# A change to a kernel

A Trainium2 kernel in raw Bass. Each change is traced through the code before it is run; then its result is given, and at the end why.

## The inputs

From the reference program:

~~~python
kernel_name = 'mk_adj_seq_d4_adj_r2_c84df9'
~~~

The reference program's inputs, by name, type and shape:

~~~text
x: float32 [8, 1024, 256]
adj: float32 [8, 1024, 1024]
L0_gnn_fc_w: float32 [256, 256]
L0_gnn_fc_b: float32 [256]
L0_gnn_q_w: float32 [1, 256]
L0_gnn_q_b: float32 [1]
L0_gnn_k_w: float32 [1, 256]
L0_gnn_k_b: float32 [1]
L1_gnn_Wq: float32 [256, 256]
L1_gnn_bq: float32 [256]
L1_gnn_Wk: float32 [256, 256]
L1_gnn_bk: float32 [256]
L1_gnn_Wc: float32 [256, 256]
L1_gnn_gamma: float32 [256]
L1_gnn_beta: float32 [256]
L2_gnn_Wq: float32 [256, 256]
L2_gnn_bq: float32 [256]
L2_gnn_Wk: float32 [256, 256]
L2_gnn_bk: float32 [256]
L2_gnn_Wv: float32 [256, 256]
L2_gnn_bv: float32 [256]
L2_gnn_Wo: float32 [256, 256]
L2_gnn_bo: float32 [256]
L2_gnn_gamma: float32 [256]
L2_gnn_beta: float32 [256]
L3_gnn_Wq: float32 [256, 256]
L3_gnn_bq: float32 [256]
L3_gnn_Wk: float32 [256, 256]
L3_gnn_bk: float32 [256]
L3_gnn_Wv: float32 [256, 256]
L3_gnn_bv: float32 [256]
L3_gnn_Wo: float32 [256, 256]
L3_gnn_bo: float32 [256]
L3_gnn_g1: float32 [256]
L3_gnn_b1: float32 [256]
L3_gnn_g2: float32 [256]
L3_gnn_b2: float32 [256]
L3_gnn_Wf1: float32 [256, 1024]
L3_gnn_bf1: float32 [1024]
L3_gnn_Wf2: float32 [1024, 256]
L3_gnn_bf2: float32 [256]
~~~

## The kernel

This version passes the check below. Parts that the changes do not touch are left out, as marked.

~~~python
from contextlib import ExitStack
import concourse.bass as bass
from concourse import mybir
F32 = mybir.dt.float32
BF16 = mybir.dt.bfloat16
ACT = mybir.ActivationFunctionType
ALU = mybir.AluOpType
AX = mybir.AxisListType
P = 128
N = 1024
D = 256
T = N // P
C = D // P
HALF = 512
H = 8
DK = D // H
FF = 4 * D
F = FF // P
AUG = 3 * DK + 1
# ... lines 20 to 23 left out
EARLY_EXPS = (1, 2, 5, 6)
EARLY_MASKS = (3, 4, 6, 7)
EPS = 1e-5
AUG_DMAS = 6
# ... lines 28 to 45 stand in the diff
N_ACT = sum(o == "A" for _, _, o in UNITS)
N_DVE = N_LIN - N_ACT
LIN_BANKS = 4
def bank_of(name, i):
    return PLACE[(name, i)] % LIN_BANKS + (LIN_BANKS if name in UPPER else 0)
CONSTS = 8
NORM_ORDER = [(0, 0, 0), (0, 1, 0), (0, 2, 0), (0, 0, 1), (0, 1, 1), (0, 3, 0), (0, 2, 1), (0, 3, 1),
# ... lines 53 to 57 left out
START = 3
def emptied_before(name, i):
    at = PLACE[(name, i)]
    a = sum(o == "A" for _, _, o in UNITS[:at])
    return a, at - a
def build(nc, a, out):
    B = out.shape[0]
    with ExitStack() as ctx:
        def sb(name, shape, dt=F32):
            return ctx.enter_context(nc.sbuf_tensor(name, shape, dt))
        def sem(name):
            return ctx.enter_context(nc.semaphore(name))
        ps = ctx.enter_context(nc.psum_tensor("ps", [P, 8, HALF], F32))
        flat = ps[:, :, :].rearrange("p b n -> p (b n)")
        x_in = sb("x_in", [P, T, D])
        y = sb("y", [P, T, D])
        y_t = sb("y_t", [P, C, N])
        o_t = y_t
        values = sb("values", [P, T, D])
# ... lines 77 to 79 left out
        region_q = sb("region_q", [P, 4096])
        region_k = sb("region_k", [P, 4096])
        region_p = sb("region_p", [P, 4096])
        q_aug = region_q[:, :].bitcast(BF16).rearrange("p (h n) -> p h n", h=H)
        k_aug = region_k[:, :].bitcast(BF16).rearrange("p (h n) -> p h n", h=H)
# ... lines 85 to 95 stand in the diff
                  region_k[:, :].rearrange("p (f n) -> p f n", f=4)]
        fcw = region_q[:, 0:C * D].rearrange("p (c n) -> p c n", c=C)
        bias_rep = region_q[:, 1024:1024 + 3 * C * P].rearrange("p (s c n) -> p s c n", s=3, c=C)
        v_head = [sb(f"v_head{i}", [P, T, 2 * DK]) for i in range(2)]
        o_raw = [sb(f"o_raw{i}", [P, HALF]) for i in range(2)]
# ... lines 101 to 103 left out
        w = {n: sb(f"w_{n}", [P, C, D + (n == "fc")]) for n in
             ("fc", "q1", "k1", "c1", "q2", "k2", "v2", "o2", "q3", "k3", "v3", "o3")}
        wf1 = sb("wf1", [P, C, FF])
        wf2 = sb("wf2", [P, F, D])
        rows = {n: sb(f"r_{n}", [P, D]) for n in
                ("fc_b", "gamma1", "beta1", "bo2", "gamma2", "beta2", "bo3", "bf2")}
        cols = {n: sb(f"c_{n}", [P, C]) for n in
                ("q_w", "k_w", "fc_b", "bq1", "bk1", "bq2", "bk2", "bv2", "bq3", "bk3", "bv3", "g1", "b1", "g2", "b2")}
        bf1 = sb("bf1", [P, F])
        key_w = sb("key_w", [P, C, P])
        query_w = w["fc"][:, :, D]
        qk_b = sb("qk_b", [P, 2])
        qk_const = sb("qk_const", [P, 2])
# ... lines 117 to 121 left out
        q_n = sb("q_n", [P, T])
# ... lines 123 to 131 left out
        mean_var = sb("mean_var", [P, T, 2])
        var_eps = sb("var_eps", [P, T])
        minus_half = sb("minus_half", [P, T])
        rstd = sb("rstd", [P, T])
        neg_mean = sb("neg_mean", [P, T])
        shift = sb("shift", [P, T])
        weights_in = sem("weights_in")
        const_made = sem("const_made")
        ident_made = sem("ident_made")
# ... lines 141 to 146 stand in the diff
        dve_emptied = sem("dve_emptied")
        dve_step = sem("dve_step")
        pen_ready = sem("pen_ready")
# ... lines 150 to 163 left out
        ones_loaded = sem("ones_loaded")
        g_ready = sem("g_ready")
        e_ready = sem("e_ready")
        g3_ready = sem("g3_ready")
        nat_done = sem("nat_done")
        max_done = sem("max_done")
# ... lines 170 to 190 left out
        scaled = sem("scaled")
        shifted = sem("shifted")
        normal = sem("normal")
# ... lines 194 to 200 stand in the diff
                     (pv_done, 2 * H * T), (o_normal, 6), (inverted, 4), (residual, 3), (ff2_done, 4), (ff2_emptied, 4), (stored, 64)]
        per_graph += [(s, 32) for s in mask_loaded] + [(s, AUG_COUNT) for s in aug_loaded]
        per_graph += [(s, 16 * H) for s in max_row_in] + [(s, 64 * H) for s in o_moved]
        per_graph += [(s, T) for s in (pen_ready, mask_used, s_done, slack_done, leaky_done, y_ready, g_ready,
                                       e_ready, g3_ready)]
# ... lines 206 to 211 left out
        def att(b, layer, h, per, c):
            pair, k = h
            return (b * (2 * H) + pair * 2) * per + (layer * H + k) * per + c
# ... lines 215 to 225 left out
        def times(b, per):
            return b[0] * per + b[1] * per if isinstance(b, tuple) else b * per
        def wait_lin(eng, b, name, i):
            eng.wait_ge(lin_done, times(b, N_LIN) + PLACE[(name, i)] + 1)
        def wait_emptied(eng, b, name, i):
            na, nd = emptied_before(name, i)
            if UNITS[PLACE[(name, i)]][2] == "A":
                eng.wait_ge(act_emptied, times(b, N_ACT) + na + 1)
            else:
                eng.wait_ge(dve_emptied, times(b, N_DVE) + nd + 1)
        def wait_all_emptied(eng, b, name, n):
            na, nd = emptied_before(name, n - 1)
            last_a = UNITS[PLACE[(name, n - 1)]][2] == "A"
            eng.wait_ge(act_emptied, times(b, N_ACT) + na + last_a)
            eng.wait_ge(dve_emptied, times(b, N_DVE) + nd + (not last_a))
        weight_dmas = []
        block = ctx.enter_context(nc.Block())
        @block.sync
        def _(sp):
            def load(dst, src):
                sp.dma_start(dst, src).then_inc(weights_in, 16)
                weight_dmas.append(1)
            def tiled(name):
                return a[name].rearrange("(c p) n -> p c n", p=P)
            load(fcw, tiled("L0_gnn_fc_w"))
            for key, name in (("fc", "L0_fc_wT"), ("q1", "L1_gnn_Wq"), ("k1", "L1_gnn_Wk"), ("c1", "L1_gnn_Wc"),
                              ("q2", "L2_WqT"), ("k2", "L2_WkT"), ("v2", "L2_WvT"), ("o2", "L2_WoT"),
                              ("q3", "L3_gnn_Wq"), ("k3", "L3_gnn_Wk"), ("v3", "L3_gnn_Wv"), ("o3", "L3_gnn_Wo")):
                load(w[key][:, :, 0:D], tiled(name))
            load(wf1[:, :, :], tiled("L3_gnn_Wf1"))
            load(wf2[:, :, :], tiled("L3_gnn_Wf2"))
            for key, name in (("fc_b", "L0_gnn_fc_b"), ("gamma1", "L1_gnn_gamma"), ("beta1", "L1_gnn_beta"),
                              ("bo2", "L2_gnn_bo"), ("gamma2", "L2_gnn_gamma"),
                              ("beta2", "L2_gnn_beta"), ("bo3", "L3_gnn_bo"),
                              ("bf2", "L3_gnn_bf2")):
                load(rows[key][:, :], a[name].rearrange("(a n) -> a n", a=1).broadcast_to([P, D]))
            for key, name in (("q_w", "L0_gnn_q_w"), ("k_w", "L0_gnn_k_w"), ("fc_b", "L0_gnn_fc_b"), ("bq1", "L1_gnn_bq"), ("bk1", "L1_gnn_bk"),
                              ("bq2", "L2_gnn_bq"), ("bk2", "L2_gnn_bk"), ("bv2", "L2_gnn_bv"),
                              ("bq3", "L3_gnn_bq"), ("bv3", "L3_gnn_bv"),
                              ("bk3", "L3_gnn_bk"), ("g1", "L3_gnn_g1"), ("b1", "L3_gnn_b1"),
                              ("g2", "L3_gnn_g2"), ("b2", "L3_gnn_b2")):
                load(cols[key][:, :], a[name + "_columns"])
            load(bf1[:, :], a["L3_gnn_bf1_columns"])
            load(qk_b[:, 0:1], a["L0_gnn_q_b"].rearrange("(a n) -> a n", a=1).broadcast_to([P, 1]))
            load(qk_b[:, 1:2], a["L0_gnn_k_b"].rearrange("(a n) -> a n", a=1).broadcast_to([P, 1]))
            sp.wait_ge(const_made, CONSTS)
            def load_x(at):
                sp.dma_start(x_in[:, :, :], a["x"][at].rearrange("(t p) d -> p t d", p=P)).then_inc(x_loaded, 16)
            def load_adjacency(at, t):
                sp.dma_start(mask[:, t, :], a["adj"][at, t * P:(t + 1) * P, :]).then_inc(mask_loaded[t], 16)
            def graph(b, last):
# ... lines 277 to 282 stand in the diff
                    def max_row(h):
                        if h >= 2:
                            sp.wait_ge(max_row_in[h % 2], max_rows_in(b, layer, (0, h), h % 2))
                            sp.sem_inc(passed, 1)
                        sp.wait_ge(rows_taken, att(b, layer, (0, h), 1, 1))
                        sp.dma_start(q_aug[AUG - 1:AUG, h, :], max_rows[h % 2][:, :]).then_inc(max_row_in[h % 2], 16)
                    for g in range(C):
                        wait_emptied(sp, b, "k" + "23"[layer] + "." + str(g), 1)
# ... lines 291 to 299 left out
                    for h in range(4, H):
                        sp.wait_ge(aug_loaded[h], b * AUG_COUNT + 16 * AUG_DMAS * (layer + 1))
                    sp.sem_inc(passed, 1)
                    for h in range(H):
                        if h + 2 < H:
                            max_row(h + 2)
                        sp.wait_ge(o_out, att(b, layer, (0, h), 1, 1))
                        r, g = DK * (h % 4), h // 4
                        for c in range(2):
                            cut = slice(c * HALF, (c + 1) * HALF)
# ... lines 310 to 318 stand in the diff
                for g in range(4):
                    sp.wait_ge(ff2_emptied, b * 4 + g + 1)
                    sp.dma_start(out[b - 1].rearrange("(t p) d -> p t d", p=P)[:, 2 * g:2 * g + 2, :],
                                 y[:, 2 * g:2 * g + 2, :]).then_inc(stored, 16)
            load_x(0)
            for t in range(T):
                load_adjacency(0, t)
            with sp.Fori(1, B) as b:
                graph(b, False)
            graph(B, True)
            sp.wait_ge(stored, B * 64 + 64)
        @block.tensor
        def _(pe):
            pe.wait_ge(weights_in, 16 * len(weight_dmas))
            for c in range(C):
                for o in range(C):
                    nc.tensor.matmul(ps[:, 0, c:c + 1], fcw[:, o, c * P:(c + 1) * P], cols["k_w"][:, o:o + 1],
                                     start=(o == 0), stop=(o == C - 1))
                for o in range(C):
                    nc.tensor.matmul(ps[:, 1, c:c + 1], fcw[:, o, c * P:(c + 1) * P], cols["q_w"][:, o:o + 1],
                                     start=(o == 0), stop=(o == C - 1))
            pe.wait_ge(setup_dve, 1 + 3 * C)
# ... lines 341 to 344 left out
            for i, key in enumerate(("o2", "o3")):
                for c in range(C):
                    last = nc.tensor.matmul(ps[:, 4 + i, 0:D], bias_rep[:, 1 + i, c, :], w[key][:, c, :],
                                            start=(c == 0), stop=(c == C - 1))
            last.then_inc(setup_mm, 1)
            pe.wait_ge(setup_dve, 1 + 3 * C + C + 2)
            pe.wait_ge(const_made, CONSTS)
            def turn(name, i, group):
                bank = free_bank(name, i)
                for j in range(4):
                    t = 4 * (i // 2) + j
                    last = nc.tensor.transpose(ps[:, bank, j * P:(j + 1) * P],
# ... lines 357 to 369 stand in the diff
                    t = 2 * i + j
                    for c in range(tiles):
                        last = nc.tensor.matmul(ps[:, bank, j * D:(j + 1) * D], lhs(c, t), rhs[:, c, :],
                                                start=(c == 0), stop=(c == tiles - 1))
                last.then_inc(ff2_done if name == "ff2" else lin_done, 1)
            def features_by(name, i, weight, half, m):
                bank = free_bank(name, i)
                for c in range(C):
                    last = nc.tensor.matmul(ps[:, bank, :], weight[:, c, m * P:(m + 1) * P],
# ... lines 379 to 395 left out
            def y_tile(c, t):
                return y_t[:, c, t * P:(t + 1) * P]
            def attend(b, layer, t):
                base = b * 2 * T + layer * T
                if t < T:
# ... lines 401 to 403 left out
                    for k in range(T):
                        last = nc.tensor.transpose(flat[:, 4 * HALF + k * P:4 * HALF + (k + 1) * P],
                                                   scores[:, t % 3, k * P:(k + 1) * P], ident[:, :])
                    last.then_inc(t_done, 1)
                if t > 0:
                    pe.wait_ge(t_act, base + t)
                    pe.wait_ge(t_dve, base + t)
                    if layer or t > 2:
# ... lines 412 to 418 stand in the diff
                    rows_now = t == 2 and (scores_two_ahead or i == 0)
                    if rows_now:
                        pe.wait_ge(exp_done, att(b, layer, h, 2 * T, 2 * t))
# ... lines 422 to 439 left out
            def scores_for_maximum(b, layer, h, t, wait=True):
                if wait:
                    pe.wait_ge(max_done, att(b, layer, h, T, t - 1))
                for c in range(2):
                    last = nc.tensor.matmul(ps[:, 2 * (t % 2) + c, :], q_aug[0:AUG - 1, number(h), t * P:(t + 1) * P],
# ... lines 445 to 451 left out
            def with_values(b, layer, h, i, t):
# ... lines 453 to 459 left out
                for c in range(2):
                    last = nc.tensor.matmul(ps[64 * c:64 * c + 64, 6 + i, :], v_head[i][:, t, :],
# ... lines 462 to 466 left out
            def heads(b, layer, v):
# ... lines 468 to 485 left out
                pe.sem_inc(passed, 1)
# ... lines 487 to 489 left out
                for h in range(H - 2, H):
                    head(b, layer, (0, h), h % 2, False)
# ... lines 492 to 519 stand in the diff
                    pe.wait_ge(av_taken, b * 2 * T + (i // 2 + 1) * (T // 2))
                    turn("y1_t", i, y)
                wait_all_emptied(pe, b, "y1_t", 4)
                for name in ("q1", "k1"):
# ... lines 524 to 528 left out
                for t in range(T + 2):
                    if t < T:
                        if t >= 2:
                            pe.wait_ge(s_ready, b * 2 * T + T + t - 1)
                        for n in range(2):
                            for c in range(C):
                                last = nc.tensor.matmul(ps[:, 2 * (t % 2) + n, :], q_t[:, c, t * P:(t + 1) * P],
# ... lines 536 to 545 left out
                for layer, (group, ready, base) in enumerate(((y, y_ready, b * T), (x_hat, normal, b * 2 * T))):
# ... lines 547 to 554 left out
                        for name in ("q" + n, "k" + n):
                            features_by(name + ".0", half, w[name], half, 0)
                    for name in ("q" + n, "k" + n):
# ... lines 558 to 564 stand in the diff
                        turn("h_t", i, x_hat)
                    for i in (2 * half, 2 * half + 1):
# ... lines 567 to 579 stand in the diff
        @block.scalar
        def _(act):
            def empty_copy(b, name, i, dst):
                wait_lin(act, b, name, i)
                nc.scalar.copy(dst, ps[:, bank_of(name, i), :]).then_inc(act_emptied, 1)
            def empty(b, name, i, dst, func=ACT.Identity, bias=0.0, scale=1.0):
                wait_lin(act, b, name, i)
                nc.scalar.activation(dst, ps[:, bank_of(name, i), :], func, bias=bias,
                                     scale=scale).then_inc(act_emptied, 1)
            def empty_turn(b, name, half):
                dst = y_t[:, 0, half * HALF:(half + 1) * HALF]
# ... lines 591 to 628 left out
            def layer0(b, steps):
                for t in steps:
                    if t < T:
                        act.wait_ge(s_ready, times(b, 2 * T) + t + 1)
                        nc.scalar.activation(slack[:, t % 2, :], scores[:, t % 3, :], ACT.Identity,
                                             bias=slack_q[:, t:t + 1], scale=0.01).then_inc(slack_done, 1)
                    if 0 < t <= T:
                        u = t - 1
                        act.wait_ge(leaky_done, times(b, T) + u + 1)
                        nc.scalar.activation(scores[:, u % 3, :], scores[:, u % 3, :], ACT.Exp,
# ... lines 639 to 650 stand in the diff
                for half in range(2):
                    empty_copy(b, "y1_t", 2 * half, y_t[:, 0, half * HALF:(half + 1) * HALF])
                for name, dst, bias in (("q1", q_t, "bq1"), ("k1", k_t, "bk1")):
# ... lines 654 to 665 left out
                for layer in range(2):
# ... lines 667 to 669 left out
                    for u, (g, q_or_k, half) in enumerate(PART_UNITS):
# ... lines 671 to 674 left out
                        nc.scalar.activation(parts[g][:, 2 * q_or_k, half * HALF:(half + 1) * HALF],
                                             ps[:, bank_of(f"{name}.{g}", half), :], ACT.Identity,
                                             bias=cols["b" + name][:, g:g + 1]).then_inc(hi_ready, 1)
# ... lines 678 to 685 left out
                    for h in range(H - 2, H):
                        head(b, layer, (0, h), h % 2, final=h == H - 1,
                             exps=EARLY_EXPS if layer == 0 and h == H - 1 else ())
                    take_sums(b, layer, (0, H - 1), 1)
# ... lines 690 to 696 stand in the diff
                                last = nc.scalar.activation((y, x_hat)[k][:, t, :], y[:, t, :], ACT.Identity,
                                                            bias=shift[:, t:t + 1], scale=rstd[:, t:t + 1])
                                if k == 1:
# ... lines 700 to 705 stand in the diff
                    half, f = i // F, i % F
                    if i == F:
                        empty_turn(b, "h_t", 1)
# ... lines 709 to 716 stand in the diff
        @block.vector
        def _(dve):
            graph = [0]
# ... lines 720 to 722 left out
            def then(ins):
                steps[0] += 1
                ins.then_inc(dve_step, 1)
                dve.wait_ge(dve_step, body[0] * DVE_STEPS + steps[0])
            def row(name, n):
                return rows[name][:, :].rearrange("p (a d) -> p a d", a=1).broadcast_to([P, n, D])
            def unit(name, i):
                wait_lin(dve, graph[0], name, i)
                return ps[:, bank_of(name, i), :]
            def empty_turn(name, half):
                dst = y_t[:, 1, half * HALF:(half + 1) * HALF]
# ... lines 734 to 791 left out
            def maximum(b, layer, h, i, t):
                dve.wait_ge(nat_done, att(b, layer, h, T, t + 1))
                nc.vector.tensor_reduce(row_max[i][:, t:t + 1], flat[:, (t % 2) * N:(t % 2 + 1) * N], AX.X, ALU.max)\
                  .then_inc(max_done, 1)
            def cast_maxima(b, layer, h, i):
                dve.wait_ge(max_done, att(b, layer, h, T, T))
                nc.vector.tensor_copy(row_max_bf[i][:, :], row_max[i][:, :]).then_inc(max_cast, 1)
            nc.vector.memset(ones[:, :], 1.0).then_inc(setup_dve, 1)
            nc.vector.memset(minus_one[:, :], -1.0).then_inc(const_made, 1)
            for i in range(2):
                last = nc.vector.memset(v_head[i][:, :, :], 1.0)
            last.then_inc(const_made, 1)
            nc.vector.memset(minus_ones[:, :], -1.0).then_inc(const_made, 1)
            nc.vector.memset(minus_half[:, :], -0.5).then_inc(const_made, 1)
            dve.wait_ge(setup_dve, 1)
            dve.wait_ge(weights_in, 16 * len(weight_dmas))
            for i, key in enumerate(("fc_b", "bv2", "bv3")):
                for c in range(C):
                    nc.vector.tensor_scalar(bias_rep[:, i, c, :], ones[:, :], cols[key][:, c:c + 1], None, ALU.mult)\
                      .then_inc(setup_dve, 1)
            dve.wait_ge(setup_mm, 1)
            for c in range(C):
                nc.vector.tensor_scalar(key_w[:, c, :], ones[:, :], ps[:, 0, c:c + 1], None, ALU.mult)\
                  .then_inc(setup_dve, 1)
            nc.vector.tensor_copy(query_w, ps[:, 1, 0:C]).then_inc(setup_dve, 1)
            for i in range(2):
                last = nc.vector.tensor_tensor(qk_const[:, i:i + 1], ps[:, 2 + i, 0:1], qk_b[:, i:i + 1], ALU.add)
            last.then_inc(setup_dve, 1)
            for i, key in enumerate(("bo2", "bo3")):
                nc.vector.tensor_tensor(rows[key][:, :], rows[key][:, :], ps[:, 4 + i, 0:D], ALU.add)\
                  .then_inc(const_made, 1)
            dve.wait_ge(const_made, CONSTS)
            def layer0(b, steps):
                for t in steps:
                    if t < T:
# ... lines 827 to 833 stand in the diff
                                                            ALU.mult, ALU.max))
                        nc.vector.tensor_scalar(neg_top[:, t:t + 1], top[:, t:t + 1], -1.0, None, ALU.mult)\
                          .then_inc(s_ready, 1)
                    if 0 < t <= T:
                        u = t - 1
                        s = scores[:, u % 3, :]
                        dve.wait_ge(slack_done, times(b, T) + u + 1)
                        nc.vector.scalar_tensor_tensor(s, s, q_n[:, u:u + 1], slack[:, u % 2, :], ALU.add, ALU.max)\
                          .then_inc(leaky_done, 1)
                    if START - 1 < t <= T + 1:
                        copy_probs(b, 0, t - 2)
                    if t > 2:
                        u = t - 3
                        then(nc.vector.reciprocal(rden[:, u:u + 1], denom[:, u:u + 1]))
# ... lines 848 to 866 stand in the diff
                graph[0] = body[0] = b
                steps[0] = norms[0] = 0
                copy_probs(b, 0, 0)
                layer0(b, range(START, T + 3))
                for half in range(2):
                    nc.vector.tensor_copy(y_t[:, 1, half * HALF:(half + 1) * HALF], unit("y1_t", 2 * half + 1))\
                      .then_inc(dve_emptied, 1)
# ... lines 874 to 911 left out
                        then(nc.vector.tensor_tensor(y[:, u, :], y[:, u, :], rows["gamma1"][:, :], ALU.mult))
                        nc.vector.tensor_tensor(y[:, u, :], y[:, u, :], rows["beta1"][:, :], ALU.add).then_inc(y_ready, 1)
                for layer in range(2):
# ... lines 915 to 963 left out
                    for at, i, k in NORM_ORDER:
# ... lines 965 to 969 left out
                        if (layer, k) != (0, 1):
                            nc.vector.tensor_tensor(part, unit("o" + n, i).rearrange("p (t d) -> p t d", t=2),
                                                    part, ALU.add).then_inc(dve_emptied, 1)
# ... lines 973 to 976 left out
                        if layer == 0 and (i, k) in SCALED_AFTER:
                            u = SCALED_AFTER[(i, k)]
                            part = y[:, 2 * u:2 * u + 2, :]
                            dve.wait_ge(normal_y, b * 4 + u + 1)
                            nc.vector.tensor_tensor(part, part, row("gamma2", 2), ALU.mult).then_inc(scaled, 1)
# ... lines 982 to 995 stand in the diff
            whole(B, True)
        @block.gpsimd
        def _(pool):
            for s, per in per_graph:
                pool.sem_inc(s, per)
# ... lines 1001 to 1003 left out
            for m in (ident, ident_bf):
                nc.gpsimd.affine_select(out=m[:, :], in_=m[:, :], compare_op=ALU.not_equal, fill=1.0, base=0,
                                        pattern=[[-1, P]], channel_multiplier=1).then_inc(const_made, 1)
# ... lines 1007 to 1019 left out
            def inverse_deviation(b, tiles):
# ... lines 1021 to 1026 left out
                else:
                    power.then_inc(power_done, 1)
                    pool.wait_ge(power_done, b * len(NORM_ORDER) + norms[0] - T)
                    nc.gpsimd.tensor_tensor(shift[:, cut], neg_mean[:, cut], rstd[:, cut], ALU.mult)\
                      .then_inc(rstd_ready, 1)
            def penalties(b, tiles):
                for t in tiles:
                    pool.wait_ge(mask_loaded[t], times(b, 32) + 16)
                    if t >= 3:
                        pool.wait_ge(t_done, times(b, 2 * T) + t - 2)
                    elif t == 0:
                        pool.wait_ge(pv_done, times(b, 2 * H * T))
# ... lines 1039 to 1044 stand in the diff
                for t in range(T):
                    inverse_deviation(b, range(t, t + 1))
                for layer in range(2):
                    wait_all_emptied(pool, b, ("v2", "v3")[layer], 4)
                    copy_values(b, layer, FIRST, 0)
                    nc.gpsimd.tensor_tensor(y[:, :, :], y[:, :, :],
                                            rows[("bo2", "bo3")[layer]][:, :].rearrange("p (a d) -> p a d", a=1)
                                            .broadcast_to([P, T, D]), ALU.add).then_inc(residual, 1)
# ... lines 1053 to 1066 left out
                    for at, i, k in NORM_ORDER:
                        if at == layer:
                            inverse_deviation(b, range(2 * i, 2 * i + 2))
                            if layer == 0 and (i, k) in SCALED_AFTER:
# ... lines 1071 to 1073 left out
                                nc.gpsimd.tensor_tensor(part, part,
                                                        rows["beta2"][:, :].rearrange("p (a d) -> p a d", a=1)
                                                        .broadcast_to([P, 2, D]), ALU.add).then_inc(shifted, 1)
                pool.wait_ge(normal, b * 2 * T + 2 * T)
                nc.gpsimd.tensor_tensor(y[:, :, :], y[:, :, :],
                                        rows["bf2"][:, :].rearrange("p (a d) -> p a d", a=1)
# ... lines 1080 to 1086 stand in the diff
LAYOUTS = {"L0_fc_wT": "L0_gnn_fc_w", "L2_WqT": "L2_gnn_Wq", "L2_WkT": "L2_gnn_Wk", "L2_WvT": "L2_gnn_Wv",
           "L2_WoT": "L2_gnn_Wo"}
COLUMNS = ("L0_gnn_q_w", "L0_gnn_k_w", "L0_gnn_fc_b", "L1_gnn_bq", "L1_gnn_bk", "L2_gnn_bq", "L2_gnn_bk", "L2_gnn_bv",
           "L3_gnn_bq", "L3_gnn_bk", "L3_gnn_bv", "L3_gnn_g1", "L3_gnn_b1", "L3_gnn_g2", "L3_gnn_b2", "L3_gnn_bf1")
# ... lines 1091 to 1111 left out
~~~

## The check

Each version is built for the chip and then run in the instruction-level simulator with its race detector on. The run must end, and the outputs must be finite and agree with the reference within bounds. A version can fail by a data race, a semaphore race, a deadlock, NaN or inf, wrong values, a read of memory that it has not written, or a refusal by the build. The simulator fills memory that was never written with NaN and refuses most reads of bytes that still belong to an earlier tile.

## Change 1, to the kernel above

~~~diff
--- before.py
+++ after.py
@@ -28,18 +28,18 @@
 AUG_COUNT = 16 * 2 * AUG_DMAS
 LOWEST = -3.0e38
 LINEAR = [
-    ("x_t", range(4), "AD"), ("key0", range(2), "A"), ("proj0", range(8), "D"),
     ("y1_t", range(4), "AD"), ("q1", range(4), "AD"), ("k1", range(4), "AD"), ("v1", range(4), "AD"),
     ("y2_t", range(2), "AD"), ("q2.0", range(1), "D"), ("k2.0", range(1), "D"),
     ("y2_t", range(2, 4), "AD"), ("q2.0", range(1, 2), "D"), ("k2.0", range(1, 2), "D"),
-    ("q2.1", range(2), "D"), ("k2.1", range(2), "D"), ("v2", range(4), "A"), ("o2", range(4), "D"),
+    ("q2.1", range(2), "D"), ("k2.1", range(2), "D"), ("v2", range(4), "A"),
+    ("x_t", range(4), "A"), ("key0", range(2), "A"), ("o2", range(4), "D"), ("proj0", range(8), "A"),
     ("y3_t", range(2), "AD"), ("q3.0", range(1), "D"), ("k3.0", range(1), "D"),
     ("y3_t", range(2, 4), "AD"), ("q3.0", range(1, 2), "D"), ("k3.0", range(1, 2), "D"),
     ("q3.1", range(2), "D"), ("k3.1", range(2), "D"), ("v3", range(4), "A"), ("o3", range(4), "D"),
     ("h_t", range(2), "AD"), ("ff1", range(8), "A"), ("h_t", range(2, 4), "AD"), ("ff1", range(8, 16), "A"),
 ]
 PART_UNITS = [(0, 0, 0), (0, 1, 0), (0, 0, 1), (0, 1, 1), (1, 0, 0), (1, 0, 1), (1, 1, 0), (1, 1, 1)]
-UPPER = ("q2.1", "k2.1", "v2", "q3.1", "k3.1", "v3")
+UPPER = ("proj0", "q2.1", "k2.1", "v2", "q3.1", "k3.1", "v3")
 UNITS = [(name, i, owners[i % len(owners)]) for name, units, owners in LINEAR for i in units]
 PLACE = {(name, i): at for at, (name, i, _) in enumerate(UNITS)}
 N_LIN = len(UNITS)
@@ -85,11 +85,13 @@
         probs = region_p[:, :].rearrange("p (r n) -> p r n", r=RING)
         parts = [region_p[:, 0:2 * N].bitcast(BF16).rearrange("p (s n) -> p s n", s=4),
                  sums_t[:, :, :].rearrange("p c n -> p (c n)").bitcast(BF16).rearrange("p (s n) -> p s n", s=4)]
-        mask_exp = x_in[:, :, :].rearrange("p (s t) d -> p s (t d)", s=2)
+        mask_exp = sb("mask_exp", [P, 2, N])
+        values0 = sb("values0", [P, T, D])
+        key_row = sb("key_row", [P, N])
         q_t = region_q[:, 0:C * N].rearrange("p (c n) -> p c n", c=C)
         k_t = region_q[:, C * N:2 * C * N].rearrange("p (c n) -> p c n", c=C)
         scores = region_p[:, 0:3 * N].rearrange("p (r n) -> p r n", r=3)
-        key_row = region_p[:, 3 * N:4 * N]
+        x_t = region_k[:, 0:C * N].rearrange("p (c n) -> p c n", c=C)
         slack = sums_t
         probs_t = region_k[:, 0:2 * N].rearrange("p (r t q) -> p r t q", r=2, t=T)
         hidden = [region_q[:, :].rearrange("p (f n) -> p f n", f=4),
@@ -141,6 +143,7 @@
         setup_mm = sem("setup_mm")
         setup_dve = sem("setup_dve")
         x_loaded = sem("x_loaded")
+        x_biased = sem("x_biased")
         mask_loaded = [sem(f"mask_loaded{t}") for t in range(T)]
         lin_done = sem("lin_done")
         act_emptied = sem("act_emptied")
@@ -194,7 +197,8 @@
         ff2_done = sem("ff2_done")
         ff2_emptied = sem("ff2_emptied")
         stored = sem("stored")
-        per_graph = [(x_loaded, 16), (ones_loaded, 16), (lin_done, N_LIN), (act_emptied, N_ACT), (dve_emptied, N_DVE),
+        per_graph = [(x_loaded, 16), (ones_loaded, 16), (lin_done, PLACE[("x_t", 0)]),
+                     (act_emptied, emptied_before("x_t", 0)[0]), (x_biased, 1), (dve_emptied, N_DVE),
                      (dve_step, DVE_STEPS - DVE_STEPS_START), (hi_ready, 8 * C), (nat_done, 2 * H * T),
                      (max_done, 2 * H * T), (st_done, 2 * H * 2 * T), (exp_done, 2 * H * 2 * T),
                      (masked_dve, 2 * H * len(DVE_TILES)), (masked_pool, 2 * H * len(POOL_TILES)),
@@ -277,6 +281,7 @@
                 for t in range(T):
                     sp.wait_ge(mask_used, b * T + t + 1)
                     sp.dma_start(mask[:, t, :], a["adj_t"][b - 1, t * P:(t + 1) * P, :]).then_inc(mask_loaded[t], 16)
+                load_x(b - 1 if last else b)
                 sp.wait_ge(y_ready, b * T + T)
                 sp.dma_start(k_aug[AUG - 1:AUG, :, :], minus_one[:, :]).then_inc(ones_loaded, 16)
                 for layer in range(2):
@@ -310,9 +315,6 @@
                             for dst, at in ((o_t, 2 * DK * c), (sums_t, 2 * DK * c + DK)):
                                 sp.dma_start(dst[r:r + DK, g, cut], o_raw[h % 2][at:at + DK, :])\
                                   .then_inc(o_moved[h % 2], 16)
-                    if layer == 0 and not last:
-                        sp.wait_ge(g3_ready, b * T + T)
-                        load_x(b)
                 if not last:
                     for t in range(T):
                         load_adjacency(b, t)
@@ -357,13 +359,14 @@
                                                group[:, t, (i % 2) * P:(i % 2 + 1) * P], ident[:, :])
                 last.then_inc(lin_done, 1)
             def free_bank(name, i):
-                at = PLACE[(name, i)]
-                if at < LIN_BANKS:
-                    pe.wait_ge(act_emptied, times(graph[0], N_ACT))
-                    pe.wait_ge(dve_emptied, times(graph[0], N_DVE))
-                else:
-                    wait_emptied(pe, graph[0], *UNITS[at - LIN_BANKS][:2])
-                return bank_of(name, i)
+                bank = bank_of(name, i)
+                for before, j, _ in reversed(UNITS[:PLACE[(name, i)]]):
+                    if bank_of(before, j) == bank:
+                        wait_emptied(pe, graph[0], before, j)
+                        return bank
+                pe.wait_ge(act_emptied, times(graph[0], N_ACT))
+                pe.wait_ge(dve_emptied, times(graph[0], N_DVE))
+                return bank
             def nodes_by(name, i, lhs, rhs, tiles):
                 bank = 4 + i if name == "ff2" else free_bank(name, i)
                 for j in range(2):
@@ -412,7 +415,7 @@
                         pe.wait_ge(av_taken, base + t - 2)
                     for k in range(T):
                         last = nc.tensor.matmul(ps[:, 6 + (t - 1) % 2, 0:D], probs_t[:, (t - 1) % 2, k, :],
-                                                values[:, k, :], start=(k == 0), stop=(k == T - 1))
+                                                (values0, values)[layer][:, k, :], start=(k == 0), stop=(k == T - 1))
                     last.then_inc(av_done, 1)
             def head(b, layer, h, i, scores_two_ahead, first=False):
                 for t in range(T):
@@ -492,28 +495,29 @@
                 for t in range(T - LAG, T):
                     with_values(b, layer, (0, H - 1), 1, t)
             graph = [0]
-            def start(b):
+            def next_keys(b):
                 graph[0] = b
-                pe.wait_ge(x_loaded, times(b, 16) + 16)
+                pe.wait_ge(x_loaded, b * 16 + 32)
                 for i in range(4):
                     turn("x_t", i, x_in)
                 wait_all_emptied(pe, b, "x_t", 4)
                 for i in range(2):
                     bank = free_bank("key0", i)
                     for c in range(C):
-                        last = nc.tensor.matmul(ps[:, bank, :], key_w[:, c, :], y_t[:, c, i * HALF:(i + 1) * HALF],
+                        last = nc.tensor.matmul(ps[:, bank, :], key_w[:, c, :], x_t[:, c, i * HALF:(i + 1) * HALF],
                                                 start=(c == 0), stop=(c == C - 1))
                     last.then_inc(lin_done, 1)
+            def next_values(b):
                 for t in range(T):
                     bank = free_bank("proj0", t)
                     for c in range(C):
-                        last = nc.tensor.matmul(ps[:, bank, 0:D + 1], y_tile(c, t), w["fc"][:, c, :],
+                        last = nc.tensor.matmul(ps[:, bank, 0:D + 1], x_t[:, c, t * P:(t + 1) * P], w["fc"][:, c, :],
                                                 start=(c == 0), stop=(c == C - 1))
                     last.then_inc(lin_done, 1)
             def whole(b, final):
                 graph[0] = b
                 pe.wait_ge(ff2_emptied, b * 4)
-                wait_all_emptied(pe, b, "proj0", T)
+                wait_all_emptied(pe, (b, -1), "proj0", T)
                 for t in range(T + 1):
                     attend(b, 0, t)
                 for i in range(4):
@@ -558,7 +562,12 @@
                         for half in range(2):
                             features_by(name + ".1", half, w[name], half, 1)
                     heads(b, layer, "v" + n)
+                    if layer == 0:
+                        pe.wait_ge(max_done, att(b, 0, (0, H), T, 0))
+                        next_keys(b)
                     output_products(b, layer, "o" + n)
+                    if layer == 0:
+                        next_values(b)
                 for half in range(2):
                     pe.wait_ge(normal, b * 2 * T + T + (half + 1) * (T // 2))
                     for i in (2 * half, 2 * half + 1):
@@ -567,13 +576,15 @@
                         wait_emptied(pe, b, "h_t", i)
                     for f in range(F):
                         features_by("ff1", half * F + f, wf1, half, f)
-                if not final:
-                    start((b, 1))
-                    graph[0] = b
                 for i in range(4):
                     wait_emptied(pe, b, "ff1", (i // 2 + 1) * F - 1)
                     nodes_by("ff2", i, lambda f, t: hidden[f // 4][:, f % 4, t * P:(t + 1) * P], wf2, F)
-            start(1)
+            next_keys(0)
+            wait_all_emptied(pe, 0, "key0", 2)
+            pe.sem_inc(lin_done, PLACE[("proj0", 0)] - PLACE[("key0", 1)] - 1)
+            next_values(0)
+            wait_lin(pe, 0, "proj0", T - 1)
+            pe.sem_inc(lin_done, N_LIN - PLACE[("proj0", T - 1)] - 1)
             with pe.Fori(1, B) as b:
                 whole(b, False)
             whole(B, True)
@@ -639,12 +650,18 @@
                                              bias=neg_top[:, u:u + 1], accum_out=denom[:, u:u + 1]).then_inc(p_ready, 1)
                     if t > START - 1:
                         copy_probs(b, 0, t - 2)
-            def start(b):
-                for half in range(2):
-                    empty_copy(b, "x_t", 2 * half, y_t[:, 0, half * HALF:(half + 1) * HALF])
+            def next_keys(b):
+                for i in range(4):
+                    empty_copy(b, "x_t", i, x_t[:, i % 2, i // 2 * HALF:(i // 2 + 1) * HALF])
                 for i in range(2):
                     empty(b, "key0", i, key_row[:, i * HALF:(i + 1) * HALF], bias=qk_const[:, 1:2])
-                layer0(b, range(START))
+            def next_values(b, tiles):
+                for t in tiles:
+                    wait_lin(act, b, "proj0", t)
+                    bank = bank_of("proj0", t)
+                    nc.scalar.copy(values0[:, t, :], ps[:, bank, 0:D])
+                    nc.scalar.activation(q_n[:, t:t + 1], ps[:, bank, D:D + 1], ACT.Identity,
+                                         bias=qk_const[:, 0:1]).then_inc(act_emptied, 1)
             def whole(b, final):
                 copy_probs(b, 0, 0)
                 layer0(b, range(START, T + 2))
@@ -690,7 +707,9 @@
                     if layer == 0:
                         for t in range(len(EARLY_EXPS), T):
                             adjacency_exp(b, t)
-                    for at, i, k in NORM_ORDER:
+                            if t == len(EARLY_EXPS) + 1:
+                                next_keys(b)
+                    for place, (at, i, k) in enumerate(NORM_ORDER):
                         if at == layer:
                             act.wait_ge(rstd_ready, norm_count(b, layer, i, k))
                             for t in (2 * i, 2 * i + 1):
@@ -700,6 +719,8 @@
                                     last.then_inc(normal, 1)
                             if k == 0:
                                 last.then_inc(normal_y, 1)
+                            if place < T // 2:
+                                next_values(b, range(2 * place, 2 * place + 2))
                             if (i, k) == (2, 1):
                                 empty_turn(b, ("y3_t", "h_t")[layer], 0)
                 for i in range(2 * F):
@@ -709,8 +730,12 @@
                     empty(b, "ff1", i, hidden[f // 4][:, f % 4, half * HALF:(half + 1) * HALF], ACT.Gelu,
                           bias=bf1[:, f:f + 1])
                 if not final:
-                    start((b, 1))
-            start(1)
+                    layer0((b, 1), range(START))
+            next_keys(0)
+            next_values(0, range(T))
+            wait_emptied(act, 0, "proj0", T - 1)
+            act.sem_inc(act_emptied, N_ACT - emptied_before("proj0", T - 1)[0] - 1)
+            layer0(1, range(START))
             with act.Fori(1, B) as b:
                 whole(b, False)
             whole(B, True)
@@ -827,7 +852,7 @@
                         s = scores[:, t % 3, :]
                         dve.wait_ge(pen_ready, times(b, T) + t + 1)
                         dve.sem_inc(passed, 1)
-                        then(nc.vector.tensor_tensor_reduce(s, s, key_row, 1.0, LOWEST, ALU.add, ALU.max,
+                        then(nc.vector.tensor_tensor_reduce(s, s, key_row[:, :], 1.0, LOWEST, ALU.add, ALU.max,
                                                             top[:, t:t + 1]))
                         then(nc.vector.tensor_scalar(top2[:, t:t + 1], top[:, t:t + 1], q_n[:, t:t + 1], None, ALU.add))
                         then(nc.vector.scalar_tensor_tensor(top[:, t:t + 1], top2[:, t:t + 1], 0.01, top2[:, t:t + 1],
@@ -848,19 +873,11 @@
                         dve.wait_ge(av_done, b * 2 * T + u + 1)
                         if u == 0:
                             dve.wait_ge(stored, b * 64)
+                            dve.wait_ge(x_biased, b + 1)
                         nc.vector.scalar_tensor_tensor(y[:, u, :], ps[:, 6 + u % 2, 0:D], rden[:, u:u + 1],
                                                        x_in[:, u, :], ALU.mult, ALU.add).then_inc(av_taken, 1)
-            def start(b):
-                graph[0] = b
-                for half in range(2):
-                    nc.vector.tensor_copy(y_t[:, 1, half * HALF:(half + 1) * HALF], unit("x_t", 2 * half + 1))\
-                      .then_inc(dve_emptied, 1)
-                for t in range(T):
-                    sums = unit("proj0", t)
-                    nc.vector.tensor_tensor(values[:, t, :], sums[:, 0:D], rows["fc_b"][:, :], ALU.add)
-                    nc.vector.tensor_scalar(q_n[:, t:t + 1], sums[:, D:D + 1], qk_const[:, 0:1], None, ALU.add)\
-                      .then_inc(dve_emptied, 1)
-                wait_all_emptied(dve, b, "proj0", T)
+            def start(b, before):
+                wait_all_emptied(dve, before, "proj0", T)
                 then(nc.vector.tensor_scalar(slack_q[:, :], q_n[:, :], 0.01, None, ALU.mult))
                 layer0(b, range(START))
             def whole(b, final):
@@ -982,14 +999,14 @@
                 for half in range(2):
                     empty_turn("h_t", half)
                 if not final:
-                    start((b, 1))
+                    start((b, 1), b)
                 dve.wait_ge(residual, b * 3 + 3)
                 for i in range(4):
                     dve.wait_ge(ff2_done, b * 4 + i + 1)
                     nc.vector.tensor_tensor(y[:, 2 * i:2 * i + 2, :], ps[:, 4 + i, :].rearrange("p (t d) -> p t d", t=2),
                                             y[:, 2 * i:2 * i + 2, :], ALU.add).then_inc(ff2_emptied, 1)
                 assert final or steps[0] == DVE_STEPS, steps[0]
-            start(1)
+            start(1, 0)
             assert steps[0] == DVE_STEPS, steps[0]
             with dve.Fori(1, B) as b:
                 whole(b, False)
@@ -1039,6 +1056,11 @@
                     pool.sem_inc(passed, 1)
                     nc.gpsimd.tensor_scalar(scores[:, t % 3, :], mask[:, t, :], -1.0, 1e9, ALU.add, ALU.mult)\
                       .then_inc(pen_ready, 1)
+            def add_bias(b, before):
+                wait_lin(pool, before, "x_t", 3)
+                nc.gpsimd.tensor_tensor(x_in[:, :, :], x_in[:, :, :],
+                                        rows["fc_b"][:, :].rearrange("p (a d) -> p a d", a=1)
+                                        .broadcast_to([P, T, D]), ALU.add).then_inc(x_biased, 1)
             def whole(b, final):
                 norms[0] = 0
                 penalties(b, range(3, T))
@@ -1080,7 +1102,9 @@
                                         .broadcast_to([P, T, D]), ALU.add).then_inc(residual, 1)
                 if not final:
                     penalties((b, 1), range(3))
+                    add_bias((b, 1), b)
             penalties(1, range(3))
+            add_bias(1, 0)
             with pool.Fori(1, B) as b:
                 whole(b, False)
             whole(B, True)
~~~

### Trace

**Step 1. The diff, hunk by hunk.**
- `LINEAR`/`UPPER`: `x_t`, `key0` and `proj0` move from the head to the middle, all owned by ACT. `proj0` goes to banks 4-7.
- Buffers: `mask_exp`, `values0` and `key_row` become tensors of their own (8 + 8 + 4 KiB). New `x_t` = `region_k[:, 0:C * N]`.
- New semaphore `x_biased`; `per_graph` starting values of `lin_done` and `act_emptied` change.
- SP: `load_x` moves from after layer 0's heads (behind `g3_ready`) to after the `mask_used` loop.
- PE: `free_bank` searches backwards; `attend` reads `values0` for layer 0; `start` splits into `next_keys` and `next_values`, called around `output_products` of layer 0; there is a new prologue with `sem_inc`.
- ACT: `next_keys`, `next_values`, `layer0((b, 1), ...)`, and a prologue.
- DVE: `key_row[:, :]`; a wait on `x_biased`; `start` loses the copies.
- Pool: `add_bias` on `x_in`.

**Step 2. Places and banks.**
`y1_t` 0-3, `q1` 4-7, `k1` 8-11, `v1` 12-15, the first layer-2 group 16-23, `q2.1` 24-25, `k2.1` 26-27, `v2` 28-31, `x_t` 32-35, `key0` 36-37, `o2` 38-41, `proj0` 42-49, `y3_t` from 50, `v3` 62-65, `o3` 66-69, and the rest up to 89. `N_LIN` = 90. `x_t` takes banks 0-3, `key0` 0-1, `o2` 2,3,0,1 and `proj0` 6,7,4,5,6,7,4,5. `proj0` 4 searches back to `proj0` 0 in bank 6. `x_t` 0 searches back to `y2_t` 2 at place 20, bank 0. Natural scores used banks 0-3 since then, so PE first waits `max_done >= att(b, 0, (0, H), T, 0)`, which is every layer-0 maximum. That covers banks 0-3.

**Step 3. Do banks 4-7 have readers left when `proj0` starts?**
Bank 6 held a PV product of the last heads. PE issues `next_values` after `output_products`, which needs `o_t`, moved out of `o_raw`. Its own wait is in left-out lines, but the product cannot be right without it. `v2` shifts from banks 6,7,4,5 to 4,5,6,7. The waits in `heads` are left out and this is not settled here; both layers share that code.

**Step 4. Semaphore values in the prologue.**
`lin_done` starts at 32. `x_t` and `key0` bring it to 38. PE waits `wait_all_emptied(pe, 0, "key0", 2)`, so the increments have landed, then adds 42 - 37 - 1 = 4, giving 42. `proj0` gives 50. `wait_lin(pe, 0, "proj0", T - 1)` needs 50, then 90 - 49 - 1 = 40 gives 90 = `N_LIN`. `act_emptied` starts at the A count before `x_t`, gains 14 (the `o2` units between are D), and `act.sem_inc` fills it to `N_ACT` after a wait. `dve_emptied` starts at `N_DVE`. `x_loaded`: 16 + 16 = 32, and `next_keys(0)` waits for 32; at b = 1 the level is 48 and the wait is 16 + 32 = 48. `x_biased`: 1 + 1 = 2, and the DVE wait at b = 1 is 2. All counts meet.

**Step 5. Is `x_in` overwritten under a reader?**
DVE reads `x_in[:, u, :]` at each `av_taken` of layer 0. `load_x` follows all `mask_used` waits, whose increments are in left-out lines. The reload of `mask` with `adj_t` must follow the last use of `adj`. If that use is layer 1's attention, it needs `q1`, which needs all `av_taken` of layer 0. The printed lines show no conflict. The old overlap with `mask_exp` is gone. `add_bias` waits for `x_t` 3, so PE has read the raw values, and `rows["fc_b"]` is ordered through PE's wait on `weights_in`. The Pool operands are all SBUF, which is legal.

**Step 6. Is the bias algebra kept?**
Formerly `values` contained `fc_b`; the weighted mean of a constant row is that row because `rden` is the reciprocal of the sum. Adding it to `x_in` gives the same `y`. `q_n` still gets `qk_const[:, 0:1]`.

**Step 7. Who else holds `region_k` when `x_t` is written?**
`x_t` is 2048 fp32 columns on all 128 partitions. `k_aug` is `region_k` as bf16, `[P, 8, 1024]`. So 2048 fp32 columns are bf16 columns 0 to 4095, which are heads 0 to 3 of `k_aug`. `probs_t` uses the same columns in layer 0 of the next graph, after PE's `proj0` reads, through `t_done`. `hidden[1]` comes later still. Against layer 0's `k_aug` reads, the order is closed: PE issues `turn("x_t", ...)` after `heads`, and the Trainium skill says matmuls complete in program order. ACT waits for `lin_done` before `empty_copy`.

**Step 8. Does layer 1 still find its `k_aug`?**
`AUG` = 3 * 32 + 1 = 97. Rows 0-95 carry parts of the key, refilled per layer by the `AUG_DMAS` = 6 DMAs per head (three for q and three for k would make 6; those lines are left out). Row 96 is the constant that multiplies the maximum row of `q_aug`:
`sp.dma_start(k_aug[AUG - 1:AUG, :, :], minus_one[:, :]).then_inc(ones_loaded, 16)`.
It stands before `for layer in range(2):`. Could a left-out line repeat it for the second layer? `per_graph` has `(ones_loaded, 16)`, exactly one such DMA per graph. So the -1 row is written once and must survive layer 0.

**Step 9. Following the overwrite.**
At graph 1, layer 0, ACT's `empty_copy(b, "x_t", i, x_t[:, i % 2, ...])` writes all partitions, 96 included. Trip i = 0 writes columns 0-511, i = 1 columns 1024-1535, i = 2 columns 512-1023, i = 3 columns 1536-2047. Row 96 of heads 0, 1, 2 and 3 then holds fp32 features of x. No printed write restores it. In layer 1 the score product over all `AUG` rows takes the maximum times this row, in place of minus the maximum.

**Step 10. What the bytes are as bf16.**
Each fp32 word gives two bf16 values. The upper half is x rounded toward zero. The lower half is sixteen low mantissa bits, effectively arbitrary if x is ordinary random fp32. Its exponent field is all ones about once in 256. Partition 96 holds 2048 low halves, so about eight are NaN or inf, and many others are enormous. The products feed `ACT.Exp`: NaN stays NaN, and large positive arguments become inf. Heads 0-3 carry this into `o_t`, `o3`, normalisation and `out`. All accesses are ordered through PE and ACT semaphores, so no race precedes it.

**Step 11. Space.**
The new tensors add 20 KiB. The total cannot be formed, since several allocations are left out. A refusal remains possible but is not shown.

**Step 12. Weighing.**
The counters, banks and bias algebra hold as far as printed. The certain fault is the destroyed -1 row of `k_aug` for heads 0-3 in layer 1, present on every schedule. Because fp32 bytes are read as bf16, it should show as NaN or inf before a mere value mismatch. Merely wrong values would follow only if the low halves happened to be tame. The forecast is non-finite numbers.

Verdict before the run: it produces NaN or inf (chance of passing: 6 in 100).

### Result

The version produced NaN or inf.

~~~text
NonfiniteError: ps has 155 nonfinite elements, 0.23651123046875%
~~~

## Trying a fix

Step 9 found it: `x_t` destroys the -1 row of `k_aug`. In `ps`, 155 nonfinite elements at 0.2365% imply 65,536, or 128 by 512: likely a layer-1 score product. `x_t` needs storage that layer 1 refills; `region_q` is such storage, including `q_aug` row 96, through `max_row`.

~~~diff
--- before.py
+++ after.py
@@ -92,5 +92,5 @@
         k_t = region_q[:, C * N:2 * C * N].rearrange("p (c n) -> p c n", c=C)
         scores = region_p[:, 0:3 * N].rearrange("p (r n) -> p r n", r=3)
-        x_t = region_k[:, 0:C * N].rearrange("p (c n) -> p c n", c=C)
+        x_t = region_q[:, 0:C * N].rearrange("p (c n) -> p c n", c=C)
         slack = sums_t
         probs_t = region_k[:, 0:2 * N].rearrange("p (r t q) -> p r t q", r=2, t=T)
~~~

The -1 row now survives layer 0. PE's layer-0 reads of `q_aug` and its setup reads of `fcw` and `bias_rep` precede `x_t`'s transposes; its `proj0` reads precede the products whose results refill `region_q`. No count or space changes. The remaining risk is an unprinted user of `region_q`, or a second fault in the moved loads or the `v2` banks that the nonfinite values hid. Chance of passing: 80 in 100.

The patched version passed the check.

The run confirms that `region_q` can hold `x_t` at this point; the patched version was not run on a chip. The patch cures the fault: the -1 row is no longer overwritten. It adds no order and gives up no part of the change. That layer 1 refills `q_aug` rests partly on left-out lines: the other rows' DMAs and `max_row` for heads 0 and 1 are not printed.

## Why change 1 failed

The deciding rule comes from the code: a row written once per graph must outlive both layers. Before the change the features of x went to `y_t`, which shares no bytes with `region_k`, and `probs_t` was finished before `y_ready` let the `minus_one` DMA run. A chip would be harmed as well, since the overwrite is ordered and needs no race.

The trace in hindsight. The forecast was right. Steps 8 and 9 decided it.

Step 7 is false in "`hidden[1]` comes later still" for the `x_t` written inside a graph: `ff1` of the same graph fills `hidden[1]` before the next graph's `probs_t`.

The recounted places, banks, prologue counts (32, 38, 42, 50, 90) and 2048/256 = 8 hold. Step 10 named NaN or inf entries and `ACT.Exp` as sources; the message names `ps`, which takes products both before and after the exponential. In a score product, likely a huge finite entry times the larger maxima overflowed there.

Steps 3 and 5 rested on left-out lines, and step 8's split of six DMAs was a guess. The product over all `AUG` rows in step 9 is not printed either: the printed `scores_for_maximum` stops before row `AUG - 1`. The patched version passed with those hunks unchanged, so the check found no fault in what steps 3 and 5 left open. The failing version was built and ran, so the space of step 11 suffices.

To carry over. When a buffer is moved onto a region with other views, list every part of those views that is still to be read after the new tenant's write, and check that the new tenant does not cover it or that it is written again before that read.
